# A change to a kernel

A Trainium2 kernel in raw Bass. Each change is traced through the code before it is run; then its result is given, and at the end why.

## The inputs

From the reference program:

~~~python
kernel_name = 'mk_prb_d2_jaxref_r8_8b8ce5'
~~~

The reference program's inputs, by name, type and shape:

~~~text
L0_attn_x: float32 [8, 512, 128]
L0_attn_w_qkv: float32 [384, 128]
L0_attn_b_qkv: float32 [384]
L0_attn_w_out: float32 [128, 128]
L0_attn_b_out: float32 [128]
L0_ffn_Ws1: float32 [128, 64]
L0_ffn_Ws2: float32 [64, 128]
L0_ffn_W1: float32 [8, 128, 64]
L0_ffn_W2: float32 [8, 64, 128]
L0_ffn_Wr: float32 [128, 8]
L1_attn_w_in: float32 [384, 128]
L1_attn_w_out: float32 [128, 128]
L1_attn_beta: float32 [16, 11]
L1_ffn_gamma_light: float32 [128]
L1_ffn_wq_light: float32 [128, 512]
L1_ffn_wkv_light: float32 [128, 1024]
L1_ffn_wo_light: float32 [512, 128]
L1_ffn_q_routing_token: float32 [128]
L1_ffn_kv_routing_token: float32 [128]
L1_ffn_gamma_heavy: float32 [128]
L1_ffn_wq_heavy: float32 [128, 512]
L1_ffn_wkv_heavy: float32 [1024, 128]
L1_ffn_wo_heavy: float32 [512, 128]
~~~

## The kernel

This version passes the check below. Parts that the changes do not touch are left out, as marked.

~~~python
import math
from contextlib import ExitStack
import concourse.bass as bass
from concourse import mybir
from concourse.alu_op_type import AluOpType as ALU
ACT = mybir.ActivationFunctionType
F32 = mybir.dt.float32
BF16 = mybir.dt.bfloat16
I32 = mybir.dt.int32
AX = mybir.AxisListType
P = 128
B, S, D = 8, 512, 128
T = S // P
H0, HD0 = 16, 8
NEG = -1e30
EPS = 1e-5
Q_PART = (0, 0, 1, 1, 0, 2)
K_PART = (0, 1, 0, 1, 2, 0)
ROW_POS = HD0 * len(Q_PART)
ROW_MAX = ROW_POS + 1
ROWS = ROW_MAX + 3
class Chain:
    def __init__(self, eng, sem, turn=0, per=0):
        self.eng, self.sem, self.base, self.per, self.n = eng, sem, turn * per, per, 0
    def __call__(self, ins, held=None):
        self.n += 1
        ins.then_inc(self.sem, 1)
        self.eng.wait_ge(self.sem, self.base + self.n)
        if held is not None:
            self.eng.sem_inc(held, 1)
    def close(self):
        assert self.per in (0, self.n), (self.per, self.n)
def inv_sqrt(dve, link, v, y, t, half):
    if half == 0:
        link(dve.tensor_scalar(y.bitcast(I32), v.bitcast(I32), 1, None, ALU.logical_shift_right))
        link(dve.tensor_scalar(y.bitcast(I32), y.bitcast(I32), -1.0, float(0x5F3759DF), ALU.mult, ALU.add))
    for _ in range(2):
        link(dve.tensor_tensor(t, y, y, ALU.mult))
        link(dve.scalar_tensor_tensor(t, t, -0.5, v, ALU.mult, ALU.mult))
        link(dve.scalar_tensor_tensor(y, t, 1.5, y, ALU.add, ALU.mult))
class Mem:
    def __init__(self, nc, ctx, phase=""):
        self.nc, self.ctx, self.phase, self.sems = nc, ctx, phase, []
    def sb(self, name, shape, dt=F32):
        return self.ctx.enter_context(self.nc.sbuf_tensor(self.phase + name, shape, dt))
    def sem(self, name):
        sem = self.ctx.enter_context(self.nc.semaphore(self.phase + name))
        self.sems.append(sem.num)
        return sem
LATE_LOADS = 11
BETA_FACTOR = (1.0, 1.0, 1.0, 4.0, 1.0, 4.0, 1.0, 4.0, 1.0, 8.0, 2.0)
ROOT2 = 2.0 ** 0.5
SQUARES = ((2, 1, ROOT2, 0.0), (4, 2, ROOT2, -ROOT2), (6, 3, 2.0 * ROOT2, 0.0), (8, 4, ROOT2, -ROOT2))
PRODUCTS = ((3, 2, -1.5, 1), (5, 2, -1.0, 3), (7, 4, -1.0, 3), (9, 6, -1.0, 3), (10, 4, -1.0, 6))
# ... lines 55 to 138 left out
        def _(pe):
            pe.wait_ge(ident_made, 1)
            pe.wait_ge(w_loaded, 80)
            for c in [*range(7), *range(8, 16)]:
                pe.transpose(ps[:, c // 4, (c % 4) * P:(c % 4 + 1) * P], nat[:, c, :], g.ident[:])
            pe.wait_ge(rep_made, 1)
            for r in range(4):
                ins = pe.transpose(ps[:, 4, r * P:(r + 1) * P], rep[:, r, :, :], g.ident[:])
            ins.then_inc(turned, 1)
# ... lines 148 to 172 left out
PRIME = 3
def upto(b, per, n):
    value = b * per + n + PRIME
    return max(value, 1) if isinstance(value, int) else value
def pipelined(eng, turn, plan):
    for i in range(-2, B):
        turn(i, plan(i >= 0, -1 <= i < B - 1, i < B - 2, i), i % 2)
MAX_UNITS = [(3, (h,)) for h in range(4)] + [(2, (h,)) for h in range(4)] + [(1, (0, 1)), (1, (2, 3)), (0, (0, 1, 2, 3))]
GROUPS = H0 // 4
N_MAX = GROUPS * len(MAX_UNITS)
EXP_UNITS = ([[(h, 0, 0)] for h in range(4)] + [[(h, 1, 0), (h, 3, 3 * P)] for h in range(4)]
             + [[(h, 2, 0), (h + 1, 2, 2 * P)] for h in (0, 2)])
N_GRP = len(EXP_UNITS)
N_EXP = GROUPS * N_GRP
SLOTS = 3
PT_SLOTS = 8
QUAD_ENDS = (3, 7, 9)
QUADS = len(QUAD_ENDS)
N_PV = GROUPS * QUADS
def quad_of(u):
    grp, u = divmod(u, N_GRP)
    return grp * QUADS + next(q for q, end in enumerate(QUAD_ENDS) if u <= end)
L0_AT = {"v": 1, "hidden": 3, "logits": 4.8, "max": (4, 47.5), "parts": 0.3, "minus_max": 2.92, "norm": (0.5, 2.5, 3.5, 4.6), "turn": 8.9,
         "lay_out": (26, 40.8), "project": (11.01, 18.9), "split": (1.54, 5), "weigh": 2.01, "scores": (-0.2, 40.5), "turn_out": 3.3,
         "out_turn": 46.1, "out_project": 48}
def l0_plan(p2, p1, front, i=None):
    at = {}
    def put(u, *step):
        at.setdefault(u, []).append(step)
    if p1:
        put(L0_AT["v"], "v"), put(L0_AT["hidden"], "hidden"), put(L0_AT["logits"], "logits")
        first, end = L0_AT["max"]
        step = (end - first) / N_MAX
        for k in range(N_MAX):
            put(first + k * step, "max", k)
        for grp in range(GROUPS):
            last = first + ((grp + 1) * len(MAX_UNITS) - 1) * step
            put(last + L0_AT["parts"], "parts", grp)
            put(last + L0_AT["minus_max"], "minus_max", grp)
    if front:
        [put(u, "norm", n) for n, u in enumerate(L0_AT["norm"])]
        put(L0_AT["turn"], "turn")
        [put(u, "lay_out", n) for n, u in enumerate(L0_AT["lay_out"])]
        for n, u in enumerate(L0_AT["project"]):
            put(u, "project", n)
            for x, d in enumerate(L0_AT["split"]):
                put(u + d, "split", n, x)
    if p2:
        first, end = L0_AT["scores"]
        step = (end - first) / N_EXP
        for u in range(N_EXP):
            put(first + u * step, "scores", u)
            if u % N_GRP in QUAD_ENDS:
                put(first + (u + L0_AT["weigh"]) * step, "weigh", quad_of(u))
        for grp in range(GROUPS):
            put(first + (N_GRP * (grp + 1) + L0_AT["turn_out"]) * step, "turn_out", grp)
        put(L0_AT["out_turn"], "out_turn"), put(L0_AT["out_project"], "out_project")
    return [step for u in sorted(at) for step in at[u]]
def layer0(nc, g, w):
    with ExitStack() as ctx:
# ... lines 233 to 242 left out
        qS, kS = g.qS, g.kS
# ... lines 244 to 253 left out
        mT = m.sb("mT", [12, S], BF16)
        PT = m.sb("PT", [P, PT_SLOTS, S])
        OT = m.sb("OT", [P, S])
# ... lines 257 to 259 left out
        (xn_made, turned, xnT_made, qk_proj, full_made, rest_made, second_made, split, stored, laid, laid_late,
         v_proj, v_made, h_proj, relu, squared, l_proj, l_made, scored, maxed, m_made, m_turned, mT_made, mlaid,
         st_made, exped, pv_done, OT_made, OT_turned, o_made, o_turned, oT_made, acc_made, x_made, x_bias, xnT_kept) = loop_sems = tuple(
            m.sem(n) for n in (
                "xn_made turned xnT_made qk_proj full_made rest_made second_made split stored laid laid_late "
                "v_proj v_made h_proj relu squared l_proj l_made scored maxed m_made m_turned mT_made mlaid "
                "st_made exped pv_done OT_made OT_turned o_made o_turned oT_made acc_made x_made x_bias xnT_kept").split())
        rows_set, rows_laid, v_set, m_clear, bq_made, dch_pre, dch_post, held = (
            m.sem(n) for n in "rows_set rows_laid v_set m_clear bq_made dch_pre dch_post held".split())
        BANK_M, BANK_S, BANK_O = 7, 2, 5
        BANKS_MAX = (0, 1, 6)
        by_feature = nc.dram_tensor("by_feature", [2, 3, P, S], BF16).ap()
        LOADS = 2 * len(Q_PART) + 1
        EMPTIED = {"v": (v_made, 1), "hidden": (relu, 1), "logits": (l_made, 1), "minus_max": (mT_made, GROUPS),
                   "turn": (xnT_made, 1), "project": (full_made, 2), "turn_out": (o_made, GROUPS),
                   "out_turn": (oT_made, 1), "out_project": (x_made, 1)}
        AHEAD = {"v": 1, "hidden": 1, "logits": 1, "max": 1, "parts": 1, "minus_max": 1, "norm": 2, "turn": 2, "project": 2, "split": 2, "lay_out": 2,
                 "scores": 0, "weigh": 0, "turn_out": 0, "out_turn": 0, "out_project": 0}
        g.spent_sems = range(g.spent_sems.start, max(m.sems) + 1)
        block = ctx.enter_context(nc.Block())
        @block.sync
        def _(sp):
            for sem in loop_sems:
                sp.sem_inc(sem, PRIME)
            sp.wait_ge(rows_set, 4)
            for a in range(2):
                for rows, r, kind in [(kS[a], ROW_POS, 0), (qS[a], ROW_POS, 1)] + [(kS[a], ROW_MAX + c, 2) for c in range(3)]:
                    sp.dma_start(rows[r:r + 1, :, :], fixed[:, kind:kind + 1, :].to_broadcast([1, H0, S])).then_inc(rows_laid, 16)
            def turn(i, plan, a):
                for name, *idx in plan:
                    b = i + AHEAD[name]
                    n = idx[0] if idx else 0
                    if name == "minus_max":
                        sp.wait_ge(mT_made, upto(b, GROUPS, n + 1))
                        sp.dma_start(qS[1 - a][ROW_MAX:ROW_MAX + 3, 4 * n:4 * n + 4, :], mT[:]).then_inc(mlaid, 16)
                    elif name == "split" and idx[1] == 1:
                        sp.wait_ge(split, upto(b, 2, n + 1))
                        sp.wait_ge(laid, upto(b, 16 * LOADS, 0))
                        sp.wait_ge(laid_late, upto(b, 16 * LOADS, 0))
                        sp.dma_start(by_feature[n].rearrange("c p s -> p c s"), part[:, n, :, :]).then_inc(stored, 16)
                    elif name == "lay_out":
                        sp.wait_ge(stored, upto(b, 32, 32))
                        sp.sem_inc(held, 1)
                        sp.wait_ge(st_made, upto(b - 2, N_EXP, N_EXP // 2 * (n + 1)) if b >= 2 else 1)
                        half, landed = slice(n * H0 // 2, (n + 1) * H0 // 2), laid_late if n else laid
                        sp.dma_start(qS[a][ROW_MAX:ROW_MAX + 3, half, :], none[:].to_broadcast([3, H0 // 2, S])).then_inc(landed, 16)
                        for rows, side, parts in ((qS[a], 0, Q_PART), (kS[a], 1, K_PART)):
                            for r, c in enumerate(parts):
                                sp.dma_start(rows[HD0 * r:HD0 * r + HD0, half, :],
                                             by_feature[side, c].rearrange("(h d) s -> d h s", d=HD0)[:, half, :]).then_inc(landed, 16)
            pipelined(sp, turn, l0_plan)
            sp.wait_ge(mlaid, upto(B, 16 * GROUPS, 0))
        @block.gpsimd
        def _(pool):
# ... lines 314 to 318 left out
            pool.memset(mpart_full[:].bitcast(F32), 0.0).then_inc(m_clear, 1)
            pool.wait_ge(m_clear, 1)
            for a in range(2):
                pool.memset(va[a][:, :, :, HD0:32], 0.0).then_inc(v_set, 1)
            pool.wait_ge(v_set, 2)
            for a in range(2):
                pool.memset(va[a][:, :, :, HD0:HD0 + 1], 1.0).then_inc(v_set, 1)
            def turn(i, plan, a):
                for name, *idx in plan:
                    b = i + AHEAD[name]
                    n = idx[0] if idx else 0
                    if name == "hidden":
                        pool.wait_ge(relu, upto(b, 1, 1))
                        pool.wait_ge(acc_made, upto(b - 1, 1, 0))
                        pool.tensor_tensor(h2[1 - a][:], hr[:], hr[:], ALU.mult).then_inc(squared, 1)
                    elif name == "norm" and n == 3:
                        pool.wait_ge(xn_made, upto(b, 1, 1))
                        x_b = g.xs[:, bass.ds(b * T, T), :]
                        pool.tensor_tensor(x_b, x_b, g.bo[:].rearrange("p (a d) -> p a d", a=1).to_broadcast([P, T, P]),
                                           ALU.add).then_inc(x_bias, 1)
                    elif name == "turn":
                        pool.wait_ge(xnT_made, upto(b, 1, 1))
                        pool.sem_inc(held, 1)
                        pool.tensor_copy(g.xnT_all[:, bass.ds(b * S, S)], xnT[:]).then_inc(xnT_kept, 1)
            pipelined(pool, turn, l0_plan)
        @block.tensor
        def _(pe):
            pe.wait_ge(v_set, 4)
            def turn(i, plan, a):
                before = []
                for parts in {-2: (), -1: ((False, False, True),), B - 1: ((True, True, False),)}.get(
                        i, ((False, True, True), (True, True, True))):
                    name, *idx = [step for step in l0_plan(*parts) if step[0] in EMPTIED][-1]
                    before.append((name, i - 1 + AHEAD[name], idx[0] if idx else 0))
                for name, *idx in plan:
                    b = i + AHEAD[name]
                    n = idx[0] if idx else 0
                    if name in EMPTIED:
                        for last, of, k in before:
                            sem, per = EMPTIED[last]
                            pe.wait_ge(sem, upto(of, per, k + 1))
                        before = [(name, b, n)]
                    if name == "turn":
                        pe.wait_ge(xn_made, upto(b, 1, 1))
                        for t in range(T):
                            ins = pe.transpose(ps[:, BANK_M, t * P:(t + 1) * P], xn[:, t, :], g.ident[:])
                        ins.then_inc(turned, 1)
                    elif name == "project":
                        pe.wait_ge(xnT_made, upto(b, 1, 1))
                        pe.matmul(ps[:, BANK_M, :], lhsT=g.wt[:, n, :], rhs=xnT[:], start=True, stop=True).then_inc(qk_proj, 1)
# ... lines 369 to 380 left out
                    elif name == "max":
                        grp, u = divmod(n, len(MAX_UNITS))
                        qt, heads = MAX_UNITS[u]
                        N = (qt + 1) * P
                        if n == 0:
                            pe.wait_ge(rows_laid, 16 * 10)
                            pe.wait_ge(laid, upto(b, 16 * LOADS, 16 * LOADS))
                        if n == N_MAX // 2:
                            pe.wait_ge(laid_late, upto(b, 16 * LOADS, 16 * LOADS))
                        pe.wait_ge(maxed, upto(b, N_MAX, n - 2))
                        bank = BANKS_MAX[(b * N_MAX + n) % 3]
                        q, k = qS[1 - a], kS[1 - a]
                        for x, hh in enumerate(heads):
                            h = 4 * grp + hh
                            pe.matmul(ps[:, bank, x * N:(x + 1) * N], lhsT=q[:, h, qt * P:(qt + 1) * P],
                                      rhs=k[:, h, 0:N], start=x == 0, stop=False)
                        X = len(heads)
                        diagonals = ps[:, bank, 0:X * N].rearrange("p (x k) -> p x k", x=X)[:, :, N - P:N]
                        pe.matmul(diagonals, lhsT=g.identb[:], rhs=g.maskb[:, 0:1, :].to_broadcast([P, X, P]),
                                  start=False, stop=True).then_inc(scored, 1)
                    elif name == "minus_max":
                        pe.wait_ge(m_made, upto(b, GROUPS, n + 1))
                        for t in range(T):
                            ins = pe.transpose(ps[:, BANK_M, :].bitcast(BF16)[:, t * P:(t + 1) * P], mpart_full[:, t, :],
                                               g.identb[:])
                        ins.then_inc(m_turned, 1)
                    elif name == "scores":
                        grp, u = divmod(n, N_GRP)
                        if u == 0:
                            pe.wait_ge(mlaid, upto(b, 16 * GROUPS, 16 * (grp + 1)))
                        pe.wait_ge(exped, upto(b, N_EXP, n - SLOTS + 1))
                        for hh, kt, c in EXP_UNITS[u]:
# ... lines 413 to 417 left out
                        pe.matmul(diagonals, lhsT=g.identb[:], rhs=g.maskb[:, 1:2, :].to_broadcast([P, len(blocks), P]),
                                  start=False, stop=True).then_inc(st_made, 1)
                    elif name == "weigh":
                        grp, quad = divmod(n, QUADS)
                        end = grp * N_GRP + QUAD_ENDS[quad]
                        pe.wait_ge(exped, upto(b, N_EXP, end + 1))
                        if n == 0:
                            pe.wait_ge(v_made, upto(b, 1, 1))
                        if quad == 0:
                            pe.wait_ge(OT_made, upto(b, GROUPS, grp))
                        first = grp * N_GRP + (QUAD_ENDS[quad - 1] + 1 if quad else 0)
                        parts = [(kt, hh, u, c) for u in range(first, end + 1) for hh, kt, c in EXP_UNITS[u % N_GRP]]
# ... lines 430 to 433 left out
                    elif name == "turn_out":
                        pe.wait_ge(OT_made, upto(b, GROUPS, n + 1))
                        for t in range(T):
                            ins = pe.transpose(ps[:, BANK_M, t * P:(t + 1) * P], OT[:, t * P:(t + 1) * P], g.ident[:])
                        ins.then_inc(OT_turned, 1)
                    elif name == "out_turn":
                        pe.wait_ge(o_made, upto(b, GROUPS, GROUPS))
                        for t in range(T):
                            ins = pe.transpose(ps[:, BANK_M, t * P:(t + 1) * P], o[:, t, :], g.ident[:])
                        ins.then_inc(o_turned, 1)
                    elif name == "out_project":
                        pe.wait_ge(oT_made, upto(b, 1, 1))
                        pe.wait_ge(squared, upto(b, 1, 1))
                        for t in range(T):
                            out = ps[:, BANK_M, t * P:(t + 1) * P]
                            pe.matmul(out, lhsT=oT[:, t * P:(t + 1) * P], rhs=g.wt[:, 3, :], start=True, stop=False)
                            ins = pe.matmul(out, lhsT=h2[a][:, t * P:(t + 1) * P], rhs=g.ws2[:], start=False, stop=True)
                        ins.then_inc(acc_made, 1)
            pipelined(pe, turn, l0_plan)
        @block.scalar
        def _(act):
            act.mul(bq[:], g.bqkv[:, 0:1], HD0 ** -0.5).then_inc(bq_made, 1)
            act.wait_ge(bq_made, 1)
            def turn(i, plan, a):
                for name, *idx in plan:
                    b = i + AHEAD[name]
                    n = idx[0] if idx else 0
                    if name == "turn":
                        act.wait_ge(turned, upto(b, 1, 1))
                        act.wait_ge(l_proj, upto(b, 1, 0))
                        act.wait_ge(xnT_kept, upto(b, 1, 0))
                        act.copy(xnT[:], ps[:, BANK_M, :]).then_inc(xnT_made, 1)
                    elif name == "project":
                        act.wait_ge(qk_proj, upto(b, 2, n + 1))
                        act.wait_ge(rest_made, upto(b, 2, n))
                        act.wait_ge(stored, upto(b, 32, 16 * n - 16))
                        bias, scale = (bq[:], HD0 ** -0.5) if n == 0 else (g.bqkv[:, 1:2], 1.0)
                        act.activation(full[:], ps[:, BANK_M, :], ACT.Identity, bias=bias, scale=scale)
                        act.activation(part[:, n, 0, :], ps[:, BANK_M, :], ACT.Identity, bias=bias, scale=scale).then_inc(full_made, 1)
                    elif name == "split" and idx[1] == 0:
                        act.wait_ge(rest_made, upto(b, 2, n + 1))
                        act.copy(part[:, n, 1, :], rest[:]).then_inc(second_made, 1)
                    elif name == "hidden":
                        act.wait_ge(h_proj, upto(b, 1, 1))
                        act.wait_ge(squared, upto(b, 1, 0))
                        act.activation(hr[:], ps[:, BANK_M, :], ACT.Relu).then_inc(relu, 1)
                    elif name == "minus_max":
                        act.wait_ge(m_turned, upto(b, GROUPS, n + 1))
                        act.wait_ge(mlaid, upto(b, 16 * GROUPS, 16 * n))
                        act.copy(mT[:], ps[:, BANK_M, :].bitcast(BF16)[0:12, 0:S]).then_inc(mT_made, 1)
                    elif name == "scores":
                        act.wait_ge(st_made, upto(b, N_EXP, n + 1))
                        act.wait_ge(pv_done, upto(b, N_PV, quad_of(n - PT_SLOTS) + 1))
                        act.activation(PT[:, n % PT_SLOTS, :], ps[:, BANK_S + n % SLOTS, :], ACT.Exp).then_inc(exped, 1)
                    elif name == "weigh" and n % QUADS == QUADS - 1:
                        grp = n // QUADS
                        act.wait_ge(pv_done, upto(b, N_PV, n + 1))
                        act.wait_ge(OT_turned, upto(b, GROUPS, grp))
                        act.copy(OT[:], ps[:, BANK_O, :]).then_inc(OT_made, 1)
                    elif name == "out_turn":
                        act.wait_ge(o_turned, upto(b, 1, 1))
                        act.wait_ge(acc_made, upto(b, 1, 0))
                        act.copy(oT[:], ps[:, BANK_M, :]).then_inc(oT_made, 1)
            pipelined(act, turn, l0_plan)
        @block.vector
        def _(dve):
            chains = {}
            def turn(i, plan, a):
                link = chains.setdefault(i < 0, Chain(dve, dch_pre if i < 0 else dch_post))
                for name, *idx in plan:
                    b = i + AHEAD[name]
                    n = idx[0] if idx else 0
                    if name == "norm" and n == 0:
                        if b == 2:
                            dve.wait_ge(g.x_loaded, 16)
                        for t in range(T):
                            ins = dve.bn_stats(st[:, t, :], g.xs[:, bass.ds(b * T + t, 1), :])
                        link(ins, held)
                        for t in range(T):
                            ins = dve.bn_aggr(mv[:, t, :], st[:, t, :])
                        link(ins)
                        link(dve.tensor_scalar(rstd[:, 0, :], mv[:, :, 1], EPS, None, ALU.add))
                    elif name == "norm" and n < 3:
                        inv_sqrt(dve, link, rstd[:, 0, :], rstd[:, 1, :], rstd[:, 2, :], n - 1)
                    elif name == "norm":
                        dve.wait_ge(turned, upto(b, 1, 0))
                        for t in range(T):
# ... lines 521 to 523 left out
                    elif name == "split" and idx[1] == 0:
                        dve.wait_ge(full_made, upto(b, 2, n + 1))
                        dve.wait_ge(split, upto(b, 2, n))
                        dve.tensor_tensor(rest[:], full[:], part[:, n, 0, :], ALU.subtract).then_inc(rest_made, 1)
                    elif name == "split":
                        dve.wait_ge(second_made, upto(b, 2, n + 1))
                        dve.tensor_tensor(part[:, n, 2, :], rest[:], part[:, n, 1, :], ALU.subtract).then_inc(split, 1)
                    elif name == "v":
                        dve.wait_ge(v_set, 4)
# ... lines 533 to 543 left out
                    elif name == "max":
                        grp, u = divmod(n, len(MAX_UNITS))
                        qt, heads = MAX_UNITS[u]
                        if u == 0:
                            dve.wait_ge(m_made, upto(b, GROUPS, grp - 1))
                        dve.wait_ge(scored, upto(b, N_MAX, n + 1))
                        dve.tensor_reduce(mx[:, grp % 2, qt, heads[0]:heads[-1] + 1],
                                          ps[:, BANKS_MAX[(b * N_MAX + n) % 3], 0:len(heads) * (qt + 1) * P].rearrange("p (h k) -> p h k", h=len(heads)),
                                          AX.X, ALU.max).then_inc(maxed, 1)
                    elif name == "parts":
                        dve.wait_ge(maxed, upto(b, N_MAX, (n + 1) * len(MAX_UNITS)))
                        dve.wait_ge(m_turned, upto(b, GROUPS, n))
                        link(dve.tensor_copy(mpart[:, :, 0, :], mx[:, n % 2]))
                        link(dve.tensor_tensor(mrest[:], mx[:, n % 2], mpart[:, :, 0, :], ALU.subtract))
                        link(dve.tensor_copy(mpart[:, :, 1, :], mrest[:]))
                        dve.tensor_tensor(mpart[:, :, 2, :], mrest[:], mpart[:, :, 1, :], ALU.subtract).then_inc(m_made, 1)
                    elif name == "turn_out":
                        dve.wait_ge(OT_turned, upto(b, GROUPS, n + 1))
                        dve.wait_ge(o_turned, upto(b, 1, 0))
                        O = ps[:, BANK_M, :].rearrange("p (t h d) -> p t h d", t=T, h=4)
# ... lines 564 to 577 left out
def gates(nc, g):
    N = B * T
# ... lines 580 to 605 left out
        def _(act):
            act.wait_ge(topped, 1)
            act.activation(d[:, 1, :], d[:, 0, :], ACT.Exp).then_inc(exped, 1)
        @block.sync
        def _(sp):
            sp.wait_ge(g.late_loaded, 16 * LATE_LOADS)
        @block.gpsimd
        def _(pool):
            pool.sem_clear(g.spent_sems)
        @block.tensor
        def _(pe):
            pe.wait_ge(counted, 1)
            pe.matmul(g.ps[:, 0, 0:1], lhsT=g.ones[:], rhs=total[:], start=True, stop=True).then_inc(summed, 1)
# ... lines 619 to 632 left out
        def _(sp):
            for turns in (added, g_turned, gated, squared, y_made):
                sp.sem_inc(turns, 1)
        @block.gpsimd
        def _(pool):
            with pool.If(pool.value_load(g.any_gate[0:1, 0:1]) > 0):
                pool.memset(esel[:], 1.0).then_inc(e_set, 1)
                pool.wait_ge(e_set, 1)
                pool.affine_select(out=esel[:], in_=esel[:], compare_op=ALU.is_equal, fill=0.0, base=0,
                                   pattern=[[-2, 4], [-1, 2], [0, 64]], channel_multiplier=1).then_inc(e_set, 1)
# ... lines 643 to 667 left out
        def _(act):
            with act.If(act.value_load(g.any_gate[0:1, 0:1]) > 0):
                with act.Fori(0, B) as i:
                    act.wait_ge(g_turned, i + 2)
                    act.copy(gT[:], ps[0:8, 0, :]).then_inc(gT_made, 1)
                    for c in range(4):
                        act.wait_ge(h_made, i * 4 + c + 1)
                        act.wait_ge(gated, i * 4 + 1)
                        act.activation(r[:, c, :], ps[:, 1 + c % 2, :], ACT.Relu).then_inc(relu_made, 1)
# ... lines 677 to 693 left out
KEEP = (256, 128)
FETCH = tuple(min(k * 9.0 / 8.0, S) for k in KEEP)
N_ITERS = 50
INNER = 7
OUTER = (N_ITERS - 1) // INNER
CAP = 80.0
ROUTES = 2 * B
PICKS = KEEP[0] // 8
FILL_SLOTS = 5
TURN_SLOTS = 13
PICKED = {B - 4: 9, B - 3: 9, B - 2: 10, B - 1: PICKS - 28}
CUT_TURNS = B - 4
def routing_slots(i):
# ... lines 707 to 717 left out
        first = sum(count for turn, count in PICKED.items() if turn < i)
# ... lines 719 to 721 left out
    return [[(name, int(n)) for name, n in (step.split() for step in slot)] for slot in slots]
def over(steps, slots, end):
    spread, each = [], len(slots) / end
    for k, step in enumerate(steps):
        for slot in slots[int(k * each):int((k + 1) * each)] if k < end else ():
            spread.extend(slot)
        spread.append(step)
    return spread if end < len(steps) else spread + [step for slot in slots[int(end * each):] for step in slot]
FRONT = ([("turn_xn", 0), ("turn_xr", 0), ("cheb_k", 0), ("cheb_q", 0), ("cheb_v", 0)]
# ... lines 731 to 733 left out
COST = {"sum_keys": 0.75, "cheb_project": 0.5, "kv": 0}
GAPS = {"scores": 4, "turned_scores": 3, "weigh": 2, "turn_out": 2, "project_out": 0.4}
BESIDE = {(0, "turned_scores"): [("keys", 0)], (0, "weigh"): [("keys", 1)], (0, "turn_out"): [("keys", 2), ("queries", 0)],
          (1, "scores"): [("keys", 3), ("queries", 1)], (1, "turned_scores"): [("keys", 4), ("queries", 2)],
          (1, "weigh"): [("queries", 3)], (1, "turn_out"): [("queries", 4)],
          (3, "scores"): [("norm", 0)], (3, "turn_out"): [("norm", 1)]}
def l1_plan(windows, front, norm, i):
    if i == B - 1:
        return last_l1_plan()
    return l1_turn_plan(windows, front, norm, i)
def l1_turn_plan(windows, front, norm, i):
    pieces = list(FRONT) if front else []
    each = sum(COST.get(name, 1) for name, _ in FRONT) / (T * sum(GAPS.values()))
# ... lines 747 to 764 left out
def last_l1_plan():
    order = ["scores 0", "scores 1", "pick", "turned_scores 0", "weigh 0", "turned_scores 1", "scores 2", "turn_out 0", "project_out 0",
             "pick", "weigh 1", "turned_scores 2", "scores 3", "turn_out 1", "project_out 1", "pick", "pick", "place 0", "weigh 2",
             "turned_scores 3", "turn_out 2", "project_out 2", "place 1", "weigh 3", "turn_out 3", "project_out 3"]
    picks = iter(range(PICKS - PICKED[B - 1], PICKS))
    steps = [step.split() if step != "pick" else ("pick", next(picks)) for step in order]
    assert next(picks, None) is None
    return [(name, int(n)) for name, n in steps]
def layer1(nc, g):
    HL, HDL = 8, 64
    with ExitStack() as ctx:
# ... lines 776 to 798 left out
        PT = m.sb("PT", [P, 2, S])
# ... lines 800 to 803 left out
        E = m.sb("E", [P, 64])
# ... lines 805 to 812 left out
        var, rstd, norm, fine, tmp = (ob[:, 2, k * B * T:(k + 1) * B * T] for k in range(5))
# ... lines 814 to 838 left out
        Y_COLS = slice(384, 512)
        PER = {"sum_keys": T, "cheb_out": 3, "cheb_project": 4, "local_q": 4, "local_k": 4, "local_v": 4}
        DONE = {"turn_xn": xn_turned, "turn_xr": xr_turned, "cheb_k": k_proj, "cheb_q": q_proj, "cheb_v": v_proj,
                "local_q": lq_proj, "local_k": lk_proj, "local_v": lv_proj, "sum_keys": kv_prod, "cheb_out": c_out,
                "cheb_project": c_proj}
        EMPTIED = {"turn_xn": (xnT_made, 1), "turn_xr": (xlT_made, 1), "cheb_k": (raw_made, 2), "cheb_q": (raw_made, 2),
# ... lines 845 to 859 left out
        def batch_of(i, name):
            return i + (2 if name == "norm" else 1 if name in DONE or name in ("keys", "queries", "kv") else 0)
        def score_banks(i, n):
            return 4 if i == B - 1 and n % 2 else 0
        def turn_bank(i):
            return 6 if i == B - 1 else 0
        def key_tile(order):
            return tk[:, order, :, :].rearrange("p t d -> p (t d)")
        def query_tile(order):
            return tq[:, order, :]
# ... lines 870 to 876 left out
            def turn(i, plan, a):
                for name, n in plan:
                    if name == "fetch":
                        sp.wait_ge(s_stored, 16 * B)
                        sp.dma_start(s[:], g.s_dram.rearrange("r b (e n) -> (r b e) n", e=8)).then_inc(s_loaded, 16)
                    elif name == "score":
                        sp.wait_ge(score_made, 1)
                        sp.dma_start(g.sc_dram.rearrange("r (e n) -> (r e) n", e=8), E[:]).then_inc(score_out, 16)
                        sp.wait_ge(score_out, 16)
                        sp.dma_start(sc[:], g.sc_dram).then_inc(score_in, 16)
            pipelined(sp, turn, l1_plan)
        @block.gpsimd
        def _(pool):
            pool.memset(tk[:, 0, :, :], 1.0).then_inc(ones_set, 1)
            pool.memset(tq[:, 0, :], 1.0).then_inc(ones_set, 1)
            for a in range(2):
                pool.memset(lv[a][:], 1.0).then_inc(ones_set, 1)
            pool.memset(minus[:], -ROOT2).then_inc(ones_set, 1)
# ... lines 895 to 1055 left out
        def _(act):
            def square(t, n, squared):
                order, of, scale, bias = SQUARES[n]
                act.activation(t(order), t(of), ACT.Square, bias=minus[:] if bias else 0.0, scale=scale).then_inc(squared, 1)
# ... lines 1060 to 1067 left out
            def turn(i, plan, a):
                nxt = 1 - a
                for name, n in plan:
                    b = batch_of(i, name)
                    if name in DONE:
                        full = ps[:, bank_of[name, n], :]
                        if name not in ("sum_keys", "cheb_out", "cheb_project", "local_v"):
                            act.wait_ge(DONE[name], upto(b, PER.get(name, 1), n + 1))
                    if name == "turn_xn":
                        act.wait_ge(q_proj, upto(b, 1, 0))
# ... lines 1078 to 1138 left out
        def _(dve):
# ... lines 1140 to 1167 left out
            def turn(i, plan, a):
                nxt = 1 - a
                link = chains.setdefault(i < 0, Chain(dve, dch_pre if i < 0 else dch_post))
                for name, n in plan:
# ... lines 1172 to 1187 left out
                    elif name == "cheb_k":
                        dve.wait_ge(raw_made, upto(b, 2, 1))
                        dve.wait_ge(kv_prod, upto(b, T, 0))
                        dve.tensor_scalar(tk[:, 1, :, :].rearrange("p t d -> p (t d)"), raw[:, 1, :], 1.0, -1.0,
                                          ALU.min, ALU.max).then_inc(tk1, 1)
                    elif name == "cheb_q":
                        dve.wait_ge(raw_made, upto(b, 2, 2))
                        dve.wait_ge(c_out, upto(b, 3, 0))
                        dve.tensor_scalar(tq[:, 1, :], raw[:, 0, :], 1.0, -1.0, ALU.min, ALU.max).then_inc(tq1, 1)
                    elif name == "keys" and n > 0:
                        for x in ((0,), (1,), (2,), (3, 4))[n - 1]:
# ... lines 1199 to 1216 left out
                        def k(order):
                            return kvT[:, order, :]
                        def shared(order, times):
                            return kvT[:, order:order + 1, :].to_broadcast([P, times, 32])
# ... lines 1221 to 1260 left out
                    elif name == "weigh":
                        dve.wait_ge(pv_done, upto(b, T, n + 1))
                        dve.wait_ge(o_turned, upto(b, T, n))
                        O = ps[:, 2:4, 0:4 * (HDL + 1)].rearrange("p b (c d) -> p b c d", c=4)
# ... lines 1265 to 1280 left out
                    elif name == "spread" and n == 0:
                        dve.wait_ge(s_loaded, 16)
                        dve.tensor_reduce(col[:, MX:MX + 1], s[:], AX.X, ALU.max).then_inc(rmax_made, 1)
                    elif name == "spread":
                        dve.wait_ge(max_turned, 1)
# ... lines 1286 to 1338 left out
FILLS = [("gather", 0), ("turn_pick", 0), ("turn_xg", 0), ("kept_q", 0), ("kept_k", 0), ("kept_k", 1), ("kept_v", 0), ("kept_v", 1),
         ("scatter", 0)]
def heavy_plan(attend, front, pick, i):
    order = ["scores 0", "scores 1", "gather 0", "turn_pick 0", "turn_xg 0", "turned_scores 0", "turned_scores 1",
             "pick 0", "kept_q 0", "weigh 0", "weigh 1", "kept_k 0", "kept_k 1", "turn_out 0", "kept_v 0",
             "project_out 0", "kept_v 1", "scatter 0"]
    mine = {"gather": front, "turn_xg": front, "turn_pick": front, "kept_q": front, "kept_k": front, "kept_v": front, "pick": pick}
    steps = [(name, int(n)) for name, n in (step.split() for step in order)]
    return [(name, n) for name, n in steps if mine.get(name, attend)]
def heavy(nc, g, out):
    HL, HDL = 8, 64
    NK, NQ = KEEP
    KT = NK // P
    with ExitStack() as ctx:
# ... lines 1353 to 1364 left out
        PT = m.sb("PT", [P, 2, KT, S])
# ... lines 1366 to 1375 left out
        dch_pre, dch_post, held, ones_set, stored = (m.sem(n) for n in "dch_pre dch_post held ones_set stored".split())
        Y_COLS = slice(384, 512)
        BANK = {fill: 6 + k % 2 for k, fill in enumerate(FILLS)}
        DONE = {"gather": (gathered, xg_made, 1), "turn_xg": (xg_turned, xgT_made, 1), "turn_pick": (pick_turned, pickT_made, 1),
# ... lines 1380 to 1382 left out
        def batch_of(i, name):
            return i + (2 if name == "pick" else 1 if name != "scatter" and name in DONE else 0)
        @block.sync
        def _(sp):
            for sem in loop_sems:
                sp.sem_inc(sem, PRIME)
            def turn(i, plan, a):
                for name, n in plan:
                    b = batch_of(i, name)
                    if name == "scatter":
                        sp.wait_ge(x_made, upto(b, 1, 1))
                        sp.dma_start(out[bass.ds(b, 1)].rearrange("b (t p) d -> p (b t) d", p=P),
                                     g.xs[:, bass.ds(b * T, T), :]).then_inc(stored, 16)
            pipelined(sp, turn, heavy_plan)
            sp.wait_ge(stored, 16 * B)
        @block.gpsimd
        def _(pool):
            for a in range(2):
                pool.memset(v[a][:], 1.0).then_inc(ones_set, 1)
# ... lines 1402 to 1490 left out
            def turn(i, plan, a):
                nxt = 1 - a
                for name, n in plan:
                    b = batch_of(i, name)
                    if name in ("gather", "turn_xg", "kept_q", "kept_k"):
                        done, _, per = DONE[name]
                        act.wait_ge(done, upto(b, per, n + 1))
                        full = ps[:, BANK[name, n], :]
                    if name == "gather":
                        act.wait_ge(xg_turned, upto(b, 1, 0))
                        act.wait_ge(v_made, upto(b, 2, 0))
                        kept = full[:, 0:(KT + 1) * (D + 1)].rearrange("p (c d) -> p c d", d=D + 1)
                        act.copy(wk[:], kept[:, 0:KT, D])
                        act.copy(xg[:].rearrange("p (c d) -> p c d", d=D), kept[:, :, 0:D]).then_inc(xg_made, 1)
                    elif name == "turn_xg":
                        act.wait_ge(v_proj, upto(b, 2, 0))
                        act.activation(xgT[:], full[:, 0:NK + NQ], ACT.Identity, bias=0.0, scale=g.gh[:]).then_inc(xgT_made, 1)
                    elif name == "kept_q":
                        act.wait_ge(scored, upto(b - 1, 2, 0))
                        act.mul(q[nxt][:], full.rearrange("p (c n) -> p c n", c=4), HDL ** -0.5).then_inc(q_made, 1)
                    elif name == "kept_k":
                        act.copy(k[nxt][:, 2 * n:2 * n + 2, :], full.rearrange("p (c n) -> p c n", c=2)).then_inc(k_made, 1)
                    elif name == "turned_scores":
                        act.wait_ge(st_made, upto(b, 2, n + 1))
                        act.wait_ge(pv_done, upto(b - 1, 2, n + 1))
                        act.activation(PT[:, n], ps[:, 2 * n:2 * n + 2, :], ACT.Exp).then_inc(exped, 1)
                    elif name == "turn_out":
                        act.wait_ge(o_turned, upto(b, 1, 1))
                        act.wait_ge(y_done, upto(b, 1, 0))
                        act.copy(oT[:], ps[:, 0, :]).then_inc(oT_made, 1)
                    elif name == "project_out":
                        act.wait_ge(y_done, upto(b, 1, 1))
                        act.wait_ge(scattered, upto(b, 1, 0))
                        act.copy(y[:], ps[:, 5, Y_COLS]).then_inc(y_made, 1)
            pipelined(act, turn, heavy_plan)
        @block.vector
        def _(dve):
            dve.wait_ge(ones_set, 2)
            chains = {}
            def turn(i, plan, a):
                nxt = 1 - a
                link = chains.setdefault(i < 0, Chain(dve, dch_pre if i < 0 else dch_post))
                for name, n in plan:
                    b = batch_of(i, name)
                    if name == "pick":
                        dve.wait_ge(pick_turned, upto(b, 1, 0))
                        for t in range(T):
                            dve.tensor_scalar(pick[:, t, 0:NK], g.iota[:], g.place[:, t, bass.ds(b, 1)], None, ALU.is_equal)
                            ins = dve.tensor_scalar(pick[:, t, NK:NK + NQ], g.iota[:, 0:NQ], g.place[:, t, bass.ds(b + B, 1)],
                                                    None, ALU.is_equal)
                        ins.then_inc(picked, 1)
                    elif name == "turn_pick":
                        dve.wait_ge(pick_turned, upto(b, 1, 1))
                        dve.wait_ge(scattered, upto(b - 1, 1, 0))
                        dve.tensor_copy(pickT[nxt][:], ps[:, BANK[name, n], :]).then_inc(pickT_made, 1)
                    elif name == "kept_v":
                        dve.wait_ge(v_proj, upto(b, 2, n + 1))
                        dve.wait_ge(xg_made, upto(b, 1, 1))
                        dve.wait_ge(pv_done, upto(b - 1, 2, 0))
                        dve.tensor_scalar(v[nxt][:, n, :, 0:HDL], ps[:, BANK[name, n], :].rearrange("p (h d) -> p h d", h=HL),
                                          wk[:, n:n + 1], None, ALU.mult).then_inc(v_made, 1)
                    elif name == "scores":
                        dve.wait_ge(scored, upto(b, 2, n + 1))
                        dve.wait_ge(below_made, upto(b - 1, 2, n + 1))
                        scores = ps[:, 2 * n:2 * n + 2, :].rearrange("p b (c k) -> p (b c) k", c=2)
                        mine = mx[:, 4 * n:4 * n + 4]
                        link(dve.tensor_reduce(mine, scores, AX.X, ALU.max))
                        dve.wait_ge(st_made, upto(b - 1, 2, n + 1))
                        dve.tensor_tensor(below[:, n], scores, mine.rearrange("p (h a) -> p h a", a=1).to_broadcast([P, 4, NK]),
                                          ALU.subtract).then_inc(below_made, 1)
                    elif name == "weigh":
                        dve.wait_ge(pv_done, upto(b, 2, n + 1))
                        if n == 0:
                            dve.wait_ge(o_turned, upto(b, 1, 0))
                        O = ps[:, 4 + n, 0:4 * (HDL + 1)].rearrange("p (c d) -> p c d", c=4)
                        link(dve.reciprocal(rsum[:, n, :], O[:, :, HDL]))
                        dve.tensor_tensor(o[:, :, n, :], O[:, :, 0:HDL],
                                          rsum[:, n, :].rearrange("p (c a) -> p c a", a=1).to_broadcast([P, 4, HDL]),
                                          ALU.mult).then_inc(o_made, 1)
                    elif name == "scatter":
                        dve.wait_ge(scattered, upto(b, 1, 1))
                        for t in range(T):
                            x_t = g.xs[:, bass.ds(b * T + t, 1), :]
                            ins = dve.scalar_tensor_tensor(
                                x_t, ps[:, BANK[name, n], t * P:(t + 1) * P].rearrange("p (a d) -> p a d", a=1),
                                g.weight[:, t, bass.ds(b + B, 1)], x_t, ALU.mult, ALU.add)
                        ins.then_inc(x_made, 1)
            pipelined(dve, turn, heavy_plan)
            dve.wait_ge(x_made, upto(B, 1, 0))
class Shared:
    def __init__(self, nc, ctx):
        m = Mem(nc, ctx)
        self.ps = ctx.enter_context(nc.psum_tensor("ps", [P, 8, 512], F32))
# ... lines 1584 to 1600 left out
        self.logits = m.sb("logits", [P, B * T, 8])
# ... lines 1602 to 1609 left out
        self.s_dram = nc.dram_tensor("s_dram", [2, B, S], F32).ap()
        self.sc_dram = nc.dram_tensor("sc_dram", [2 * B, S], F32).ap()
# ... lines 1612 to 1624 left out
_INS = ['L0_attn_x', 'L0_attn_w_qkv', 'L0_attn_b_qkv', 'L0_attn_w_out', 'L0_attn_b_out', 'L0_ffn_Ws1', 'L0_ffn_Ws2',
# ... lines 1626 to 1628 left out
def kernel(**inputs):
# ... lines 1630 to 1634 left out
    for name in _INS:
        a = _np.ascontiguousarray(inputs[name])
        arrays[f"in_{name}_dram"] = a
        args[name] = nc.dram_tensor(f"in_{name}_dram", a.shape, mybir.dt.from_np(a.dtype), kind="ExternalInput").ap()
    out = nc.dram_tensor("out_0_dram", (B, S, D), F32, kind="ExternalOutput").ap()
# ... lines 1640 to 1643 left out
~~~

## The check

Each version is built for the chip and then run in the instruction-level simulator with its race detector on. The run must end, and the outputs must be finite and agree with the reference within bounds. A version can fail by a data race, a semaphore race, a deadlock, NaN or inf, wrong values, a read of memory that it has not written, or a refusal by the build. The simulator fills memory that was never written with NaN and refuses most reads of bytes that still belong to an earlier tile.

## Change 1, to the kernel above

~~~diff
--- before.py
+++ after.py
@@ -192,23 +192,32 @@
 def quad_of(u):
     grp, u = divmod(u, N_GRP)
     return grp * QUADS + next(q for q, end in enumerate(QUAD_ENDS) if u <= end)
-L0_AT = {"v": 1, "hidden": 3, "logits": 4.8, "max": (4, 47.5), "parts": 0.3, "minus_max": 2.92, "norm": (0.5, 2.5, 3.5, 4.6), "turn": 8.9,
+L0_AT = {"v": 1, "hidden": 3, "logits": 4.8, "max": (2.5, 46), "parts": 0.3, "minus_max": 2.92, "norm": (0.5, 2.5, 3.5, 4.6), "turn": 8.9,
          "lay_out": (26, 40.8), "project": (11.01, 18.9), "split": (1.54, 5), "weigh": 2.01, "scores": (-0.2, 40.5), "turn_out": 3.3,
          "out_turn": 46.1, "out_project": 48}
+AHEAD = {"v": 1, "hidden": 1, "logits": 1, "norm": 2, "turn": 2, "project": 2, "split": 2, "lay_out": 2,
+         "scores": 0, "weigh": 0, "turn_out": 0, "out_turn": 0, "out_project": 0}
+def ahead(name, idx):
+    if name == "max":
+        return 1 if idx[0] < N_MAX // 2 else 0
+    if name in ("parts", "minus_max"):
+        return 1 if idx[0] < GROUPS // 2 else 0
+    return AHEAD[name]
 def l0_plan(p2, p1, front, i=None):
     at = {}
     def put(u, *step):
         at.setdefault(u, []).append(step)
     if p1:
         put(L0_AT["v"], "v"), put(L0_AT["hidden"], "hidden"), put(L0_AT["logits"], "logits")
-        first, end = L0_AT["max"]
-        step = (end - first) / N_MAX
-        for k in range(N_MAX):
-            put(first + k * step, "max", k)
-        for grp in range(GROUPS):
-            last = first + ((grp + 1) * len(MAX_UNITS) - 1) * step
-            put(last + L0_AT["parts"], "parts", grp)
-            put(last + L0_AT["minus_max"], "minus_max", grp)
+    first, end = L0_AT["max"]
+    step = (end - first) / N_MAX
+    for half, wanted in ((1, p2), (0, p1)):
+        for k in range(N_MAX // 2) if wanted else ():
+            put(first + (k + (1 - half) * N_MAX // 2) * step, "max", half * N_MAX // 2 + k)
+        for j in range(GROUPS // 2) if wanted else ():
+            last = first + ((j + 1 + (1 - half) * GROUPS // 2) * len(MAX_UNITS) - 1) * step
+            put(last + L0_AT["parts"], "parts", half * GROUPS // 2 + j)
+            put(last + L0_AT["minus_max"], "minus_max", half * GROUPS // 2 + j)
     if front:
         [put(u, "norm", n) for n, u in enumerate(L0_AT["norm"])]
         put(L0_AT["turn"], "turn")
@@ -273,8 +282,6 @@
         EMPTIED = {"v": (v_made, 1), "hidden": (relu, 1), "logits": (l_made, 1), "minus_max": (mT_made, GROUPS),
                    "turn": (xnT_made, 1), "project": (full_made, 2), "turn_out": (o_made, GROUPS),
                    "out_turn": (oT_made, 1), "out_project": (x_made, 1)}
-        AHEAD = {"v": 1, "hidden": 1, "logits": 1, "max": 1, "parts": 1, "minus_max": 1, "norm": 2, "turn": 2, "project": 2, "split": 2, "lay_out": 2,
-                 "scores": 0, "weigh": 0, "turn_out": 0, "out_turn": 0, "out_project": 0}
         g.spent_sems = range(g.spent_sems.start, max(m.sems) + 1)
         block = ctx.enter_context(nc.Block())
         @block.sync
@@ -287,11 +294,11 @@
                     sp.dma_start(rows[r:r + 1, :, :], fixed[:, kind:kind + 1, :].to_broadcast([1, H0, S])).then_inc(rows_laid, 16)
             def turn(i, plan, a):
                 for name, *idx in plan:
-                    b = i + AHEAD[name]
+                    b = i + ahead(name, idx)
                     n = idx[0] if idx else 0
                     if name == "minus_max":
                         sp.wait_ge(mT_made, upto(b, GROUPS, n + 1))
-                        sp.dma_start(qS[1 - a][ROW_MAX:ROW_MAX + 3, 4 * n:4 * n + 4, :], mT[:]).then_inc(mlaid, 16)
+                        sp.dma_start(qS[b % 2][ROW_MAX:ROW_MAX + 3, 4 * n:4 * n + 4, :], mT[:]).then_inc(mlaid, 16)
                     elif name == "split" and idx[1] == 1:
                         sp.wait_ge(split, upto(b, 2, n + 1))
                         sp.wait_ge(laid, upto(b, 16 * LOADS, 0))
@@ -325,7 +332,7 @@
                 pool.memset(va[a][:, :, :, HD0:HD0 + 1], 1.0).then_inc(v_set, 1)
             def turn(i, plan, a):
                 for name, *idx in plan:
-                    b = i + AHEAD[name]
+                    b = i + ahead(name, idx)
                     n = idx[0] if idx else 0
                     if name == "hidden":
                         pool.wait_ge(relu, upto(b, 1, 1))
@@ -346,12 +353,11 @@
             pe.wait_ge(v_set, 4)
             def turn(i, plan, a):
                 before = []
-                for parts in {-2: (), -1: ((False, False, True),), B - 1: ((True, True, False),)}.get(
-                        i, ((False, True, True), (True, True, True))):
-                    name, *idx = [step for step in l0_plan(*parts) if step[0] in EMPTIED][-1]
-                    before.append((name, i - 1 + AHEAD[name], idx[0] if idx else 0))
+                if i > -2:
+                    name, *idx = [step for step in l0_plan(i > 0, i >= 0, i < B - 1) if step[0] in EMPTIED][-1]
+                    before.append((name, i - 1 + ahead(name, idx), idx[0] if idx else 0))
                 for name, *idx in plan:
-                    b = i + AHEAD[name]
+                    b = i + ahead(name, idx)
                     n = idx[0] if idx else 0
                     if name in EMPTIED:
                         for last, of, k in before:
@@ -389,7 +395,7 @@
                             pe.wait_ge(laid_late, upto(b, 16 * LOADS, 16 * LOADS))
                         pe.wait_ge(maxed, upto(b, N_MAX, n - 2))
                         bank = BANKS_MAX[(b * N_MAX + n) % 3]
-                        q, k = qS[1 - a], kS[1 - a]
+                        q, k = qS[b % 2], kS[b % 2]
                         for x, hh in enumerate(heads):
                             h = 4 * grp + hh
                             pe.matmul(ps[:, bank, x * N:(x + 1) * N], lhsT=q[:, h, qt * P:(qt + 1) * P],
@@ -456,7 +462,7 @@
             act.wait_ge(bq_made, 1)
             def turn(i, plan, a):
                 for name, *idx in plan:
-                    b = i + AHEAD[name]
+                    b = i + ahead(name, idx)
                     n = idx[0] if idx else 0
                     if name == "turn":
                         act.wait_ge(turned, upto(b, 1, 1))
@@ -501,7 +507,7 @@
             def turn(i, plan, a):
                 link = chains.setdefault(i < 0, Chain(dve, dch_pre if i < 0 else dch_post))
                 for name, *idx in plan:
-                    b = i + AHEAD[name]
+                    b = i + ahead(name, idx)
                     n = idx[0] if idx else 0
                     if name == "norm" and n == 0:
                         if b == 2:
~~~

### Trace

1. Hunks in order.
- Constants: `L0_AT["max"]` goes from (4, 47.5) to (2.5, 46). Module-level `AHEAD` and `ahead(name, idx)` appear. `l0_plan` puts max 22..43 and parts/minus_max 2, 3 under `p2` early in the turn, and max 0..21 with parts/minus_max 0, 1 under `p1` late.
- The local `AHEAD` goes.
- SP: batch from `ahead`; the `minus_max` DMA targets `qS[b % 2]`; semaphore mlaid.
- Pool, ACT, DVE: batch from `ahead`.
- PE: batch from `ahead`; `before` (guard of PSUM bank 7) becomes one entry; max reads `qS[b % 2]`, `kS[b % 2]`; banks 0, 1, 6.

2. Arithmetic of the plan. N_MAX = 4·11 = 44, N_EXP = 40. `half * N_MAX // 2` is (1·44)//2 = 22, and the GROUPS form gives 2. Step = 43.5/44 = 0.9886.
- Batch i: max 22..43 from 2.5 to 23.3; parts 2 at 12.69, minus_max 2 at 15.31; parts 3 at 23.56, minus_max 3 at 26.18.
- Batch i+1: max 0..21 from 24.25 to 45.01; parts 0 at 34.44, minus_max 0 at 37.06; parts 1 at 45.31, minus_max 1 at 47.93.

Every index of a batch appears once, first half in turn b-1 and second in turn b.

3. Edges. `pipelined` gives turn -2 front only, turn -1 `p1` and front (max 0..21 of batch 0), turn 0 all three (max 22..43 of batch 0). Turn 6 has `p2` and `p1`. Turn 7 has `p2` only, so it runs max 22..43 of batch 7. The second half of the last batch is not lost, and no batch 8 begins.

4. Does the bank ring for max still hold? Issue order is batch i 22..43, then batch i+1 0..21, so b·44+n rises by one each time. `pe.wait_ge(maxed, upto(b, N_MAX, n - 2))` for global index G asks for G-2 real reduces, meaning G-3 is read, which is the previous owner of bank G%3. At b=0, n=0 the value is 1, met by PRIME. At b=0, n=22 it is 23, which is 20 reduces, indices 0..19; the owner was index 19. The ring is safe.

5. `mx[:, grp % 2]`: groups run 2, 3 of batch i, then 0, 1 of i+1, so parity alternates. DVE `m_made` with grp-1 for group 0 of batch 1 is 4-1+3 = 6, three real parts, meaning group 2 of batch 0, the previous user of slot 0. That parts step lies at 12.69, before 24.25. For `parts`, `m_turned` upto(b, 4, n) asks that the previous transpose has read `mpart`. Parts 2 in turn b needs minus_max 1, at 47.93 of turn b-1. This closes without a cycle.

6. Do scores get their max rows in time? Scores step = 40.7/40 = 1.0175. Group 0 starts at -0.2 and group 1 at 9.98, and their minus_max 0, 1 were in the turn before. Group 2 starts at 20.15 after minus_max 2 at 15.31. Group 3 starts at 30.33 after minus_max 3 at 26.18. The wait `mlaid, upto(b, 64, 16 * (grp + 1))` precedes each. ACT waits mlaid upto(b, 64, 16n) before it rewrites mT, so the DMAs sharing mlaid are serial, and one cannot fill another's count (the Trainium skill's DMA page warns of exactly that for two in flight).

7. The new tenant: second-half max of batch i now reads `qS[i % 2]` and `kS[i % 2]` in turn i, the turn in which `lay_out` overwrites that pair for batch i+2. Can lay_out hit heads 8..15 too soon?
- lay_out 0 at 26 writes heads 0..7 after st_made 20 of batch i. Max 22..43 reads heads 8..15 only, and scores 0..19 cover heads 0..7.
- lay_out 1 at 40.8 writes heads 8..15 after st_made 40. Scores 30 waited for mlaid 64 of batch i, which follows parts 3, which follows all 44 reduces. Every max matmul and every minus_max DMA into the pair is therefore complete.

The overlap is closed by the st_made wait.

8. Are heads 8..15 laid before max 22? `laid_late, upto(b, 16 * LOADS, 16 * LOADS)` stands at n == 22. By turn b, lay_out 1 of b+1 has also been issued on laid_late. Could its increments meet batch b's wait? In turn b-1 SP at `split` waits laid_late upto(b+1, ..., 0), all of batch b, before that lay_out. The count was full already. The same split wait covers laid for n == 0.

9. minus_max 2 writes rows 49..51 of heads 8..11 in `qS[b % 2]`, after m_made of group 2. The `none` values it replaces were read by the finished max matmuls; groups 0 and 1 wrote heads 0..7, disjoint from later max reads.

10. Bank 7 across turns. Previous plan = `l0_plan(i > 0, i >= 0, i < B - 1)`.
- i=-1: (F, F, T), last is project 1, batch -2+2 = 0, full_made ≥ 5.
- i=0: (F, T, T), last is minus_max 1 at 47.93, `ahead` 1, batch 0, mT_made ≥ 0+2+3 = 5, right.
- i=1..6: out_project at 48, x_made of batch i-1.
- i=7: (T, T, F), again out_project, batch 6.

All match the turn really run. Within a turn each EMPTIED step waits for the one before; near the end the order is out_turn 46.1, minus_max 47.93, out_project 48.

11. Deadlock on SP: lay_out 0 (26) comes before minus_max 3 (26.18). It needs stored of batch i+2 (second split at 23.9) and st_made 20 (scores 19 at 19.13), which need no more than mlaid 48 of batch i. Each wait points to an earlier or the same plan step.

12. Names: `ahead` handles `split` and `norm` through AHEAD, and all five engines call it. The left-out branches receive the same b as before. No operand form, tile or bank number is new.

13. Forecast: nothing found breaks. The riskiest access is second-half max on a pair that lay_out reuses in the same turn, closed by `sp.wait_ge(st_made, upto(b - 2, N_EXP, N_EXP // 2 * (n + 1)) ...)`. What remains is the unprinted lines.

Verdict before the run: it passes the check (chance of passing: 88 in 100).

### Result

The version failed with a semaphore race.

~~~text
SemaphoreRace: Activation (I-4513) waits for semaphore $122 l0_stored >= 19, which can be met by SP (I-236) (incremented it to 19) and also by SP (I-240) (incremented it to 35): on hardware the wait may pass after either.
~~~

## Trying a fix

The Activation wait is `act.wait_ge(stored, upto(b, 32, 16 * n - 16))`: 32 - 16 + PRIME = 19 for b = 1, n = 0, in turn -1. It counts the first `stored` DMA of batch 0, which brings 19. The second brings 35; SP issues it without waiting for the first. It is ordered neither after this wait nor after that increment. Before the change, `max` 0 at 4 waited on PE for `laid`. SP had issued those loads after waiting for both stores, so `project` 0 at 11.01 and its `qk_proj` carried that order to Activation. The new `"max": (2.5, 46)` and split halves put `max` 0 at 24.25. From turn 0 on, `scores` 0 carries it through `mlaid`; turn -1 has none. A repair must make the wait count both stores. Changing its count keeps the new plan and needs no ordering of SP's DMAs.

~~~diff
--- before.py
+++ after.py
@@ -473,5 +473,5 @@
                         act.wait_ge(qk_proj, upto(b, 2, n + 1))
                         act.wait_ge(rest_made, upto(b, 2, n))
-                        act.wait_ge(stored, upto(b, 32, 16 * n - 16))
+                        act.wait_ge(stored, upto(b, 32, 0))
                         bias, scale = (bq[:], HD0 ** -0.5) if n == 0 else (g.bqkv[:, 1:2], 1.0)
                         act.activation(full[:], ps[:, BANK_M, :], ACT.Identity, bias=bias, scale=scale)
~~~

For b = 1 the wait becomes 35 and counts both DMAs. Batch 1's stores follow `split`, which follows `project` and this wait, so no uncounted increment races. For n = 1 the value is unchanged; for b = 0 it is 3, met by PRIME. Batch b-1's stores stand in the previous turn's plan and need no later projection, so no cycle appears. The remaining risk is another order that the early `max` 0 supplied to a left-out line. Chance of passing: 85 in 100.

The patched version passed the check.

The pass bears out the forecast; a chip did not run the patched version. The patch cures the fault. What it gives up is that Activation's part of `project` 0 may no longer run beside the previous batch's second store, an overlap that only turn -1 still allowed. "A repair must make the wait count both stores" is too strong: SP could instead wait for the first store before issuing the second.

## Why change 1 failed

The rule is that a wait for at least a count of DMA increments, if the increments that the waiting engine already knows of do not meet it, is sound only if each increment it does not count is ordered after the wait or after the increments it counts. The Trainium skill's page "DMA: Bandwidth & Descriptors" gives the ground: two DMAs in flight on one semaphore can fill each other's counts. A chip could overwrite `part` while the first store still reads it (not run).

The trace in hindsight. No step visited ACT's `act.wait_ge(stored, upto(b, 32, 16 * n - 16))`. Step 12 passed over the untouched lines because names, operands and b stay the same, without asking which waits had lain between them and the moved max units. Step 6 even cited the hazard of two DMAs on one semaphore, but applied it only to `mlaid`; step 8 asked the same question only of `laid_late` and `laid`. Step 11 used `stored` on SP alone.

The printed code was enough. Step 2 has the new position of max 0, and step 3 listed turn -1's contents yet checked only that no unit was lost. Setting 24.25 against `project` at 11.01, and asking what the old position 4 had ordered, would have led to the wait. Step 13's conclusion that nothing breaks is therefore false; the deciding steps 2 and 8 hold, and the patched version keeps the plan that they recount.

To carry over. When a wait-carrying step moves later in a software pipeline, recheck every untouched wait for part of a semaphore's increments that it used to precede, starting with the prologue turn, where no earlier turn supplies the order.
